# A change to a kernel

A Trainium2 kernel in raw Bass. Each change is traced through the code before it is run; then its result is given, and at the end why.

## The inputs

From the reference program:

~~~python
kernel_name = 'mk_gnn_ffn_d1_gnn_r8_e6a30b'
~~~

The reference program's inputs, by name, type and shape:

~~~text
x: float32 [6250, 256]
src: int32 [200000]
dst: int32 [200000]
L0_gnn_W: float32 [256, 256]
L0_gnn_b: float32 [256]
L0_ffn_W_gat: float32 [256, 16]
L0_ffn_att_src: float32 [4, 4]
L0_ffn_att_dst: float32 [4, 4]
L0_ffn_b_gat: float32 [16]
L0_ffn_ln_gamma: float32 [16]
L0_ffn_ln_beta: float32 [16]
L0_ffn_W1: float32 [4, 256, 512]
L0_ffn_b1: float32 [4, 512]
L0_ffn_W2: float32 [4, 512, 256]
L0_ffn_b2: float32 [4, 256]
L0_ffn_edge_index: int32 [2, 131072]
~~~

## The kernel

This version passes the check below. Parts that the changes do not touch are left out, as marked.

~~~python
import concourse.bass as bass
from concourse import mybir
from concourse.alu_op_type import AluOpType as ALU
from contextlib import ExitStack
F32 = mybir.dt.float32
BF16 = mybir.dt.bfloat16
I32 = mybir.dt.int32
ACT = mybir.ActivationFunctionType
AX = mybir.AxisListType
P = 128
KEY_BIAS = 0x10000000
FIELD = 0x1FFF
LOW_BITS = 7
EPS = 1e-5
NEG = -3.0e38
def sort_plan(width, by_column):
    steps, cur = [], 0
    levels = LOW_BITS + (width - 1).bit_length()
    def negated(k, t):
        g = t >> (k - LOW_BITS)
        return g % 2 == 0 and g != (width - 1) >> (k - LOW_BITS)
    def sign_changes(k):
        c = 1 << (k - 1 - LOW_BITS)
        change = [negated(k - 1, t) != negated(k, t) for t in range(width)]
        whole = 0
        while (whole + 1) * 4 * c <= width and change[whole * 4 * c:(whole + 1) * 4 * c] == [False] * c + [True] * 2 * c + [False] * c:
            whole += 1
        runs, t = [], whole * 4 * c
        while t < width:
            end = t
            while end < width and change[end]:
                end += 1
            if end > t:
                runs.append((t, end))
            t = max(end, t + 1)
        return c, whole, runs
    def add(kind, *what):
        nonlocal cur
        steps.append((kind, cur, *what))
        if kind != "flip":
            cur ^= 1
    for k in range(1, LOW_BITS + 1):
        for j in range(k - 1, -1, -1):
            add("low", 1 << j, j == k - 1)
    for k in range(LOW_BITS + 1, levels + 1):
        add("turn", "F")
        add("flip", *sign_changes(k))
        for j in range(k - LOW_BITS - 1, -1, -1):
            add("high", 1 << j)
        add("turn", "T")
        for j in range(LOW_BITS - 1, -1, -1):
            add("low", 1 << j, False)
    if by_column:
        add("turn", "F")
    return steps, cur
FIRST_W, SECOND_W, ROUTE_W = 512, 1088, 1088
PLANS = {"first": sort_plan(FIRST_W, True), "second": sort_plan(SECOND_W, True), "route": sort_plan(ROUTE_W, False)}
WIDTHS = {"first": FIRST_W, "second": SECOND_W, "route": ROUTE_W}
TURNS = {net: [s for s in PLANS[net][0] if s[0] == "turn"] for net in PLANS}
def gnn_ffn_kernel(nc, x, src, dst, gnn_W, gnn_b, W_gat, att_src, att_dst, b_gat, ln_gamma, ln_beta,
                   W1, b1, W2, b2, edge_index, out):
    N, D = x.shape
    E1 = src.shape[0]
    E2 = edge_index.shape[1]
    EXP, _, HID = W1.shape
    HEADS = att_src.shape[0]
    FEAT = HEADS * EXP
    ROW = FEAT + 2 * HEADS
    DX = D + ROW
    WX = DX + ROW
    NX = DX + 6
    KC = D // P
    FC = HID // P
    NB = -(-N // P)
    NBP = NB + 1
    TAIL = N - (NB - 1) * P
    CHUNKS = 2
    RAW_W = (500, 1101)
    MORE = 64
    C_E = (P * RAW_W[0], P * 1024 + MORE * (RAW_W[1] - 1024))
    C_COUNTED = (C_E[0], P * RAW_W[1])
    C_W = (FIRST_W, SECOND_W)
    assert sum(C_E) == E1
    WIN = 2
    G = WIN * P
    RING = 8
    PRING = 3
    ROWS_RING = 16
    RELEASE = 5
    LOADS = 4
    C_WINS = [-(-e // G) for e in C_E]
    C_STEPS = [w + NB - 1 for w in C_WINS]
    WIN_FROM, STEP_FROM = (0, C_WINS[0]), (0, C_STEPS[0])
    WINS, STEPS = sum(C_WINS), sum(C_STEPS)
    halves = lambda n: [(0, n)] if n <= 300 else [(0, n // 2), (n // 2, n)]
    STEP_PARTS = [halves(n) for n in C_STEPS]
    WIN_PARTS = [halves(n) for n in C_WINS]
    LAYS = [[(0, 0), (1, 0)] + [(stage, h) for h in range(len(STEP_PARTS[c])) for stage in (2, 3)]
            + [(4, h) for h in range(len(WIN_PARTS[c]))] for c in range(CHUNKS)]
    LAY_MAX = max(b - a for parts in STEP_PARTS + WIN_PARTS for a, b in parts)
    E2_W = E2 // P
    HQ = 10
    DIGITS_FROM, DIGITS_END = 64, 24
    ROUTE_MARKS = 98
    MARKS = NB
    GG = EXP - 1
    CHT = 4
    NCH = NB // CHT
    REST = NB - NCH * CHT
    GW = -(-(E2 + P * MARKS) // (P * GG * NCH))
    HCOLS = E2_W
    TG = GW * GG * NCH
    BLOCK_WAITS = 9
    NS = FEAT + HEADS
    NC = NS + HEADS + 1
    ctx = ExitStack()
    with ctx:
        dram = lambda n, s, d=F32: nc.dram_tensor(n, s, d, kind="Internal").ap()
        brow_d = dram("brow_d", (3, WX), BF16)
        keys2_d = dram("keys2_d", (P * ROUTE_W,), I32)
        h_d = dram("h_d", (NBP * P, DX))
        xT_d = dram("xT_d", (P, NBP, KC * P))
        tab_d = dram("tab_d", (P * NBP, ROW))
        y_d = dram("y_d", (NB * P, EXP, D))
        sums_d = dram("sums_d", (P * TG, ROW))
        def sb(name, shape, dt=F32):
            return ctx.enter_context(nc.sbuf_tensor(name, shape, dt))
        def sem(name):
            return ctx.enter_context(nc.semaphore(name))
        BLOCKS = {net: -(-WIDTHS[net] // P) for net in WIDTHS}
        T_W = {net: BLOCKS[net] * P for net in WIDTHS}
        SORT_AREA = max(2 * T_W["route"] + 2 * E2_W + FIRST_W * 2 + 2 * RAW_W[1] + C_STEPS[1] + 2 * HCOLS + STEPS, 11460)
        big = sb("big", [P, NBP * NX + SORT_AREA])
        nodes = big[:, 0:NBP * NX]
        nodes3 = nodes.rearrange("p (n c) -> p n c", c=NX)
        node_stats = nodes3[:, :, DX:NX]
        o = NBP * NX
        sortbuf = {net: [big[:, o:o + T_W[net]], big[:, o + T_W["route"]:o + T_W["route"] + T_W[net]]] for net in T_W}
        o += 2 * T_W["route"]
        r_src = big[:, o:o + E2_W].bitcast(I32)
        r_dst = big[:, o + E2_W:o + 2 * E2_W].bitcast(I32)
        o += 2 * E2_W
        key2 = big[:, o - 2 * E2_W:o - 2 * E2_W + TG + 1].bitcast(I32)
        raw_at = o
        edge_rows = big[:, raw_at:raw_at + 2 * FIRST_W + 2 * RAW_W[1]]
        ROWS_AT = (0, 2 * FIRST_W)
        rows_raw, cols_raw = [], []
        for c in range(CHUNKS):
            rows_raw.append(big[:, o:o + RAW_W[c]].bitcast(I32))
            cols_raw.append(big[:, o + (FIRST_W, RAW_W[1])[c]:o + (FIRST_W, RAW_W[1])[c] + RAW_W[c]].bitcast(I32))
            o += 2 * (FIRST_W, RAW_W[1])[c]
        tile_rows = [edge_rows[:, ROWS_AT[c]:ROWS_AT[c] + C_W[c]] for c in range(CHUNKS)]
        tile_cols = [edge_rows[:, ROWS_AT[c] + (FIRST_W, RAW_W[1])[c]:ROWS_AT[c] + (FIRST_W, RAW_W[1])[c] + C_W[c]].bitcast(I32)
                     for c in range(CHUNKS)]
        block_over = big[:, o:o + C_STEPS[1]]
        o += C_STEPS[1]
        dig_hi, dig_lo = big[:, o:o + HCOLS], big[:, o + HCOLS:o + 2 * HCOLS]
        o += 2 * HCOLS
        block_base = big[:, o:o + STEPS]
        o += STEPS
        assert o <= NBP * NX + SORT_AREA
        area = [NBP * NX]
        def over(*shape):
            size = 1
            for d in shape:
                size *= d
            columns = big[:, area[0]:area[0] + size]
            area[0] += size
            if len(shape) == 1:
                return columns
            if len(shape) == 2:
                return columns.rearrange("p (a b) -> p a b", a=shape[0])
            return columns.rearrange("p (a b c) -> p a b c", a=shape[0], b=shape[1])
        edge_ring = over(GG, GW, ROW)
        head_row = over(ROW)
        gat_slot = over(GG, GW).bitcast(I32)
        b_first, b_in, b_reset = over(GW), over(GW), over(GW)
        e_blk = over(GW, HEADS)
        m_run = over(GW + 1, HEADS)
        expo = over(GW, 2 * HEADS)
        keep = over(GW, HEADS)
        carry_dst, carry_sum = over(HEADS), over(NS)
        tails = over(4, NS)
        spill_lo = over(P)
        spill_hi = over(NB, NC)
        carried = over(NB, NC)
        m_carried, m_node = over(NB, HEADS), over(NB, HEADS)
        shares = over(2, NB, HEADS)
        row_vals = over(NC)
        nsum = over(NB, ROW)
        nw = [over(NB * FEAT) for _ in range(3)]
        nv = [over(NB) for _ in range(14)]
        score = [over(NB) for _ in range(EXP)]
        rank = [over(NB) for _ in range(EXP)]
        den = over(NB, HEADS)
        gate = over(EXP, NB)
        assert area[0] <= NBP * NX + SORT_AREA
        gathered = sb("gathered", [P, RING, WIN, DX])
        flat = gathered[:, :, :, :].rearrange("p r t c -> p (r t c)")
        hidden = flat[:, 0:2 * FC * CHT * P].rearrange("p (s f c) -> p s f c", s=2, f=FC)
        mid = sb("mid", [P, RING * WIN * P])
        onehot = mid[:, :].rearrange("p (r t c) -> p r t c", r=RING, t=WIN)
        junk = sb("junk", [P, RAW_W[1]], BF16)
        yst = mid[:, :].rearrange("p (s n c) -> p s n c", s=2, n=CHT)
        step_iota = sb("step_iota", [P, C_STEPS[1]])
        xn = flat[:, 0:4 * D].rearrange("p (u c) -> p u c", u=2)
        xT = flat[:, 4 * D:8 * D].rearrange("p (u c) -> p u c", u=2)
        hst = flat[:, 8 * D:8 * D + 4 * DX].rearrange("p (u t c) -> p u t c", u=2, t=2)
        wraw = flat[:, 8 * D + 4 * DX:10 * D + 4 * DX].rearrange("p (k c) -> p k c", k=KC)
        wt = flat[:, 10 * D + 4 * DX:10 * D + 4 * DX + KC * WX].rearrange("p (k c) -> p k c", k=KC)
        mark_iota = sb("mark_iota", [P, ROUTE_MARKS], I32)
        node_iota = sb("node_iota", [P, 64])
        step_rows = sb("step_rows", [P, ROWS_RING, WIN])
        split_all = sb("split_all", [P, P])
        ident = sb("ident", [P, P])
        iota_c = sb("iota_c", [P, P])
        tri = sb("tri", [P, P])
        ones = sb("ones", [P, P])
        iota_i = sb("iota_i", [P, 1], I32)
        bits = sb("bits", [P, 1], I32)
        sign = sb("sign", [P, 1])
        thr = sb("thr", [P, NBP])
        signsum = sb("signsum", [P, CHUNKS, NBP])
        zero_bf = sb("zero_bf", [P, P], BF16)
        oh_hi = sb("oh_hi", [P, HQ, 64], BF16)
        oh_lo = sb("oh_lo", [P, HQ, P], BF16)
        digit_axis = sb("digit_axis", [P, P])
        late = sb("late", [P, CHT * KC * P + NBP * ROW])
        wait_tab = late[0:1, 0:STEPS].bitcast(I32)
        ring_tab = late[32:33, 0:STEPS].bitcast(I32)
        node_tab = late[64:65, 0:STEPS].bitcast(I32)
        free_tab = late[96:97, 0:WINS].bitcast(I32)
        row_tab = late[0:1, STEPS:2 * STEPS].bitcast(I32)
        window_of = late[:, 2 * STEPS:2 * STEPS + LAY_MAX]
        assert 2 * STEPS + LAY_MAX <= CHT * KC * P + NBP * ROW
        xc = late[:, 0:CHT * KC * P].rearrange("p (n c) -> p n c", n=CHT)
        table = late[:, CHT * KC * P:].rearrange("p (n f) -> p n f", f=ROW)
        small = sb("small", [P, 16])
        small_i = sb("small_i", [P, 5], I32)
        end_idx = sb("end_idx", [P, 64], I32)
        histo = sb("histo", [P, 3, 65])
        last_row = sb("last_row", [P, P])
        edge_idx = sb("edge_idx", [P, TG], I32)
        starts = sb("starts", [P, TG + 1])
        inside = sb("inside", [P, TG + 1])
        stats = sb("stats", [P, NBP, 6])
        mv = sb("mv", [P, NBP, 2])
        std = sb("std", [P, NBP])
        rstd = sb("rstd", [P, NBP])
        brow = mid[0:1, 1216:1216 + 2 * WX].rearrange("p (a c) -> p a c", a=2)
        brow_parts = late[0:1, 0:3 * WX // 2].bitcast(BF16).rearrange("p (a c) -> p a c", a=3)
        bias3 = sb("bias3", [3, WX], BF16)
        ones_bf = sb("ones_bf", [3, P], BF16)
        bcol = sb("bcol", [P, KC])
        wg = sb("wg", [P, KC, ROW])
        att_w = sb("att_w", [P, KC, FEAT])
        att = sb("att", [P, 2, FEAT])
        gpar = sb("gpar", [P, 3, FEAT])
        weights = sb("weights", [P, EXP * (KC * HID + FC * D)])
        w1s = weights[:, 0:EXP * KC * HID].rearrange("p (e k f) -> p e k f", e=EXP, k=KC)
        w2s = weights[:, EXP * KC * HID:].rearrange("p (e k f) -> p e k f", e=EXP, k=FC)
        b1s = sb("b1s", [P, EXP, FC])
        b2s = sb("b2s", [1, EXP, D])
        tails_t = step_iota[0:NS, 0:4 * P].rearrange("p (a c) -> p a c", a=4)
        run_m = sb("run_m", [NS, P + 1])
        run_s = sb("run_s", [NS, P + 1])
        run_e = sb("run_e", [NS, 2, P])
        BANK_NODES = 512 // NC
        SPILL_PARTS = [(a, min(a + BANK_NODES, NB), at) for a, at in zip(range(0, NB, BANK_NODES), (6, 7, 0))]
        head_node = sb("head_node", [P, 2])
        head_i = sb("head_i", [P, 3], I32)
        ps = ctx.enter_context(nc.psum_tensor("ps", [P, 8 * 512], F32))
        bank = lambda b: ps[:, b * 512:(b + 1) * 512]
        h_banks = [ps[:, b * 512:(b + 2) * 512].rearrange("p (t c) -> p t c", t=2) for b in (2, 6)]
        ps_step = [bank(2 + j)[:, 0:DX] for j in range(PRING)]
        ps_hist = bank(6)[:, 0:64]
        ps_iota = bank(5)[:, 0:P]
        ps_tab = [bank(1), bank(7)]
        S = {}
        def s(name):
            if name not in S:
                S[name] = sem(name)
            return S[name]
        raw_in, w_in, w2_in = [s("raw_in0"), s("raw_in1")], s("w_in"), s("w2_in")
        X_PARTS = (0, 16, 32, 50)
# ... lines 286 to 299 left out
        tiles_ready, rows_ready, landed, slot_free = s("tiles_ready"), s("rows_ready"), s("landed"), s("slot_free")
        rows_in = [s(f"rows_in{j}") for j in range(RING)]
        onehot_ready, step_done, step_added = s("onehot_ready"), s("step_done"), s("step_added")
        digits_in, digit_ready, digit_done = s("digits_in"), s("digit_ready"), s("digit_done")
# ... lines 304 to 324 left out
        PAIR = 2 * EXP * D
        fin_slot = ([weights[:, q * PAIR:(q + 1) * PAIR] for q in range(EXP * (KC * HID + FC * D) // PAIR)]
                    + [flat[:, q * PAIR:(q + 1) * PAIR] for q in range(RING * WIN * D // PAIR)])
        fin_slot = [a.rearrange("p (t e c) -> p t e c", t=2, e=EXP) for a in fin_slot]
        FR = len(fin_slot)
        PAIRS = NB // 2
        assert PAIRS % FR == 0 and NB % 2 == 1
        fin_in = [s(f"fin_in{j}") for j in range(FR)]
        UNITS = NBP // 2
        FIRST_STEPS, FIRST_OUT = PLANS["first"]
        F_TURNS = len(TURNS["first"])
        EARLY_SIGNS, LAY_FROM = 36, F_TURNS - len(LAYS[0])
        def units_between(turn):
            level, to_low = divmod(turn, 2)
            if to_low:
                return 1 if level >= 3 else 0
            return 2 if level >= 5 else 1
# ... lines 342 to 346 left out
        STAT_FIRST, STAT_TILES = 16, 4
        stat_tiles = lambda gap: range(min(STAT_FIRST + STAT_TILES * gap, NBP), min(STAT_FIRST + STAT_TILES * (gap + 1), NBP))
        NORM_PARTS = X_PARTS
        VAR_GAP = {-(-(NORM_PARTS[m + 1] - STAT_FIRST) // STAT_TILES): m for m in (1, 2)}
        COST = {"low": 1.37, "high": 1.35, "flip": 0.5, "lay": 1.2, "tiles": 5.0, "keys": 4.0, "save": 0.3, "flags": 9.0}
        def place(entries, first, last):
            total = sum(COST.get(entry[0], 0.7) for _, entry in entries)
            where, at, spent = [], first, 0.0
            for net, entry in entries:
                at = max(at, first + int((last - first - 8) * spent / total))
                if entry[0] == "turn":
                    where.append((at, net, ("begin", *entry[1:])))
# ... lines 359 to 364 left out
                spent += COST.get(entry[0], 0.7)
            assert at <= last
            return where
        second = [("second", ("keys",))] + [("second", st) for st in PLANS["second"][0]]
        for n, lay in enumerate(LAYS[1]):
            second.insert(len(second) - 8 + n, ("second", ("lay", n)))
        second.append(("second", ("tiles",)))
        route = [("route", ("keys",))] + [("route", st) for st in PLANS["route"][0]] + [("route", ("save",)), ("route", ("flags",))]
        SIDE = place(second, RING, C_STEPS[0] - 20)
        SIDE += place(route, SIDE[-1][0] + 2, STEPS - 24)
        DVE_AT, PE_AT, ACT_AT = ([[] for _ in range(STEPS)] for _ in range(3))
        for at, net, entry in SIDE:
            if entry[0] in ("begin", "lay"):
                PE_AT[at - 3].append((net, entry))
            if entry[0] in ("begin", "save"):
                ACT_AT[at + 1].append((net, entry))
            DVE_AT[at].append((net, entry))
        chunk_of = lambda k: int(k >= STEP_FROM[1])
        load_start = lambda k: max(k // LOADS * LOADS, STEP_FROM[chunk_of(k)])
        starts_load = lambda k: load_start(k) == k
        load_count = lambda k: min(k // LOADS * LOADS + LOADS, STEP_FROM[chunk_of(k)] + C_STEPS[chunk_of(k)]) - k
        digit_steps = STEPS - DIGITS_END - DIGITS_FROM
        first_digit = lambda k: min(max(k - DIGITS_FROM, 0), digit_steps) * HCOLS // digit_steps
        digits_of = lambda k: range(first_digit(k), first_digit(k + 1))
        block = ctx.enter_context(nc.Block())
        @block.sync
        def _(sp):
            for c in range(1):
                sp.dma_start(rows_raw[0], src[0:C_E[0]].rearrange("(p t) -> p t", p=P)).then_inc(raw_in[0], 16)
                sp.dma_start(cols_raw[0], dst[0:C_E[0]].rearrange("(p t) -> p t", p=P)).then_inc(raw_in[0], 16)
            def load_x(m):
                a, b = X_PARTS[m], min(X_PARTS[m + 1], NB - 1)
                sp.dma_start(nodes3[:, a:b, 0:D], x[a * P:b * P, :].rearrange("(n p) c -> p n c", p=P)).then_inc(x_in[m], 16)
            load_x(0)
            sp.dma_start(wraw[:, :, :], gnn_W.rearrange("(k p) c -> p k c", p=P)).then_inc(w_in, 16)
            sp.dma_start(brow[:, 0, 0:D], gnn_b.rearrange("(a c) -> a c", a=1)).then_inc(w_in, 16)
            sp.dma_start(bcol[:, :], gnn_b.rearrange("(k p) -> p k", p=P), allow_slow_non_contiguous=True).then_inc(w_in, 16)
            sp.dma_start(wg[:, :, 0:FEAT], W_gat.rearrange("(k p) f -> p k f", p=P)).then_inc(wg_in, 16)
            for q, a in enumerate((att_src, att_dst)):
                sp.dma_start(att[:, q, :], a.rearrange("(o h) e -> o (h e)", o=1).to_broadcast([P, FEAT])).then_inc(wg_in, 16)
            load_x(1)
            sp.wait_ge(consts, 1)
            load_x(2)
            sp.dma_start(nodes3[0:TAIL, NB - 1, 0:D], x[(NB - 1) * P:N, :]).then_inc(x_in[2], 16)
            for raw, edges in ((rows_raw[1], src), (cols_raw[1], dst)):
                split = C_E[0] + P * 1024
                sp.dma_start(raw[:, 0:1024], edges[C_E[0]:split].rearrange("(p t) -> p t", p=P)).then_inc(raw_in[1], 16)
                sp.dma_start(raw[0:MORE, 1024:RAW_W[1]], edges[split:E1].rearrange("(p t) -> p t", p=MORE)).then_inc(raw_in[1], 16)
            e2 = edge_index.rearrange("a (p t) -> a p t", p=P)
            sp.dma_start(r_src, e2[0]).then_inc(raw2_in, 16)
            sp.dma_start(r_dst, e2[1]).then_inc(raw2_in, 16)
            for q, a in enumerate((b_gat, ln_gamma, ln_beta)):
                sp.dma_start(gpar[:, q, :], a.rearrange("(o f) -> o f", o=1).to_broadcast([P, FEAT])).then_inc(w2_in, 16)
            for e in range(EXP):
                sp.dma_start(w1s[:, e, :, :], W1[e].rearrange("(k p) f -> p k f", p=P)).then_inc(w2_in, 16)
                sp.dma_start(w2s[:, e, :, :], W2[e].rearrange("(k p) f -> p k f", p=P)).then_inc(w2_in, 16)
                sp.dma_start(b1s[:, e, :], b1[e].rearrange("(f p) -> p f", p=P), allow_slow_non_contiguous=True).then_inc(w2_in, 16)
            sp.wait_ge(bias_split, 1)
            sp.dma_start(brow_d.rearrange("(o a) c -> o a c", o=1), brow_parts[:, :, :]).then_inc(bias_stored, 16)
            sp.wait_ge(bias_stored, 16)
            sp.dma_start(bias3[:, :], brow_d[:, :]).then_inc(bias_in, 16)
            sp.dma_start(b2s[:, :, :], b2.rearrange("(o e) c -> o e c", o=1)).then_inc(w2_in, 16)
            h_u = h_d.rearrange("(u t p) c -> p u t c", t=2, p=P)
            def store_h(u, par):
                sp.wait_ge(h_copied, u + 1)
                sp.dma_start(h_u[:, bass.ds(u, 1), :, :].rearrange("p o t c -> p (o t) c"),
                             hst[:, par, :, :]).then_inc(h_stored[par], 16)
            with sp.Fori(0, UNITS // 2) as i:
                for par in range(2):
                    store_h(2 * i + par, par)
            store_h(UNITS - 1, 0)
            def note_window(i, j):
                sp.wait_ge(rows_in[j], 32 * i + 32)
                sp.sem_inc(landed, 1)
            def free_window(w):
                steps = sp.value_load(free_tab[0:1, bass.ds(w, 1)], min_val=1, max_val=STEPS)
                sp.wait_ge(step_done, steps)
                sp.sem_inc(slot_free, 1)
            sp.wait_ge(tab_ready, 1)
            for w in range(RING):
                note_window(0, w)
                if w >= RELEASE:
                    free_window(w - RELEASE)
            turn_over = (WIN_FROM[1] + RELEASE) // RING
            with sp.Fori(1, turn_over) as i:
                for j in range(RING):
                    note_window(i, j)
                    free_window(i * RING + j - RELEASE)
            for j in range(RING):
                w = turn_over * RING + j
                note_window(turn_over, j)
                if w - RELEASE == WIN_FROM[1]:
                    sp.wait_ge(tab_ready, 2)
                free_window(w - RELEASE)
            with sp.Fori(turn_over + 1, WINS // RING) as i:
                for j in range(RING):
                    note_window(i, j)
                    free_window(i * RING + j - RELEASE)
            for j in range(WINS % RING):
                note_window(WINS // RING, j)
                free_window(WINS - WINS % RING + j - RELEASE)
            sp.wait_ge(table_ready, 1)
            sp.dma_start(tab_d.rearrange("(p n) f -> p n f", p=P), table[:, :, :]).then_inc(table_stored, 16)
            def store_xT(u, par):
                sp.wait_ge(xT2_ready, u + 1)
                sp.dma_start(xT_d[:, bass.ds(2 * u, 2), :], xT[:, par, :].rearrange("p (t c) -> p t c", t=2)).then_inc(xT_stored[par], 16)
            with sp.Fori(0, UNITS // 2) as i:
                for par in range(2):
                    store_xT(2 * i + par, par)
            store_xT(UNITS - 1, 0)
            for par in range(2):
                sp.wait_ge(xT_stored[par], 16 * (UNITS // 2 + 1 - par))
            def load_chunk(start, tiles):
                sp.dma_start(xc[:, 0:tiles, :], xT_d[:, bass.ds(start, tiles), :]).then_inc(xc_in, 16)
            def expert_outputs(i, start, tiles, next_start, blocks):
                for e in range(EXP):
                    if e == EXP - 1 and next_start is not None:
                        sp.wait_ge(up_done, (i + 1) * EXP * FC)
                        load_chunk(next_start, CHT)
                    sp.wait_ge(y_copied, EXP * i + e + 1)
                    sp.dma_start(y_d[bass.ds(start * P, tiles * P), e, :].rearrange("(n p) c -> p n c", p=P),
                                 yst[:, e % 2, 0:tiles, :]).then_inc(y_stored[e % 2], 16)
                    if blocks and e < GG:
                        k = (i - 1) * GG + e
                        sp.wait_ge(block_summed, k + 1)
                        sp.dma_start(sums_d.rearrange("(p t) f -> p t f", p=P)[:, bass.ds(k * GW, GW), :],
                                     edge_ring[:, e, :, :]).then_inc(block_stored[e], 16)
            load_chunk(NCH * CHT, REST)
            expert_outputs(0, NCH * CHT, REST, 0, False)
            with sp.Fori(1, NCH) as i:
                expert_outputs(i, (i - 1) * CHT, CHT, i * CHT, True)
            expert_outputs(NCH, (NCH - 1) * CHT, CHT, None, True)
            for e in range(2):
                sp.wait_ge(y_stored[e], 16 * (NCH + 1) * EXP // 2)
            def load_final(q, j):
                sp.dma_start(fin_slot[j].rearrange("p t e c -> p t (e c)"),
                             y_d[bass.ds(q * 2 * P, 2 * P), :, :].rearrange("(t p) e c -> p t (e c)", p=P)).then_inc(fin_in[j], 16)
            def store_final(q):
                sp.wait_ge(fin_step, 2 * EXP * (q + 1))
                sp.dma_start(out[bass.ds(q * 2 * P, 2 * P), :].rearrange("(t p) c -> p t c", p=P),
                             nodes[:, bass.ds(q * 2 * NX, 2 * NX)].rearrange("p (t c) -> p t c", t=2)[:, :, 0:D]).then_inc(fin_out, 16)
            for j in range(FR):
                load_final(j, j)
            with sp.Fori(0, PAIRS // FR - 1) as i:
                for j in range(FR):
                    store_final(i * FR + j)
                    load_final((i + 1) * FR + j, j)
            for j in range(FR):
                store_final(PAIRS - FR + j)
                if j == 0:
                    sp.dma_start(fin_slot[0][0:TAIL, 0, :, :], y_d[(NB - 1) * P:N, :, :]).then_inc(fin_in[0], 16)
            sp.wait_ge(fin_step, (2 * PAIRS + 1) * EXP)
            sp.dma_start(out[(NB - 1) * P:N, :], nodes[0:TAIL, (NB - 1) * NX:(NB - 1) * NX + D]).then_inc(fin_out, 16)
            sp.wait_ge(fin_out, 16 * (PAIRS + 1))
        @block.gpsimd
        def _(pool):
            nc.gpsimd.memset(nodes[:, (NB - 1) * NX:NBP * NX], 0.0).then_inc(consts, 1)
            nc.gpsimd.memset(ident[:, :], 0.0).then_inc(consts, 1)
            nc.gpsimd.memset(tri[:, :], 1.0).then_inc(consts, 1)
            pool.wait_ge(consts, 3)
            nc.gpsimd.affine_select(out=ident[:, :], in_=ident[:, :], compare_op=ALU.not_equal, fill=1.0, base=0,
                                    pattern=[[-1, P]], channel_multiplier=1).then_inc(consts, 1)
            nc.gpsimd.affine_select(out=tri[:, :], in_=tri[:, :], compare_op=ALU.is_ge, fill=0.0, base=0,
                                    pattern=[[1, P]], channel_multiplier=-1).then_inc(consts, 1)
            nc.gpsimd.memset(ones[:, :], 1.0).then_inc(consts, 1)
            nc.gpsimd.memset(zero_bf[:, :], 0.0).then_inc(consts, 1)
            nc.gpsimd.iota(iota_i[:, :], [[0, 1]], base=0, channel_multiplier=1).then_inc(consts, 1)
            nc.gpsimd.iota(iota_c[:, :], [[1, P]], base=0, channel_multiplier=0,
                           allow_small_or_imprecise_dtypes=True).then_inc(consts, 1)
            nc.gpsimd.iota(thr[:, :], [[-P, NBP]], base=0, channel_multiplier=0,
                           allow_small_or_imprecise_dtypes=True).then_inc(consts, 1)
            nc.gpsimd.iota(step_iota[:, :], [[1, C_STEPS[1]]], base=0, channel_multiplier=0,
                           allow_small_or_imprecise_dtypes=True).then_inc(consts, 1)
            nc.gpsimd.iota(mark_iota[:, :], [[1, ROUTE_MARKS]], base=0, channel_multiplier=ROUTE_MARKS).then_inc(consts, 1)
            nc.gpsimd.iota(node_iota[:, :], [[P, 64]], base=0, channel_multiplier=1,
                           allow_small_or_imprecise_dtypes=True).then_inc(consts, 1)
            nc.gpsimd.memset(ones_bf[:, :], 1.0).then_inc(consts, 1)
            def normalise(u):
                par = u % 2
                pool.wait_ge(norm1_ready, sum(2 * u >= a for a in NORM_PARTS[:-1]))
                if u >= 2:
                    pool.wait_ge(xn_turned, u - 1)
                for t in range(2):
                    b = 2 * u + t
                    last = nc.gpsimd.tensor_scalar(xn[:, par, t * D:(t + 1) * D], nodes[:, b * NX:b * NX + D],
                                                   mv[:, b, 0:1], rstd[:, b:b + 1], ALU.subtract, ALU.mult)
                last.then_inc(xn_ready, 1)
            pool.wait_ge(wt_copied, 1)
            nc.gpsimd.tensor_copy(brow_parts[:, 0, :], brow[:, 0, :]).then_inc(bias_ready, 1)
            pool.wait_ge(bias_ready, 1)
            nc.gpsimd.tensor_tensor(brow[:, 1, :], brow[:, 0, :], brow_parts[:, 0, :], ALU.subtract).then_inc(bias_ready, 1)
            pool.wait_ge(bias_ready, 2)
            nc.gpsimd.tensor_copy(brow_parts[:, 1, :], brow[:, 1, :]).then_inc(bias_ready, 1)
            pool.wait_ge(bias_ready, 3)
            nc.gpsimd.tensor_tensor(brow[:, 0, :], brow[:, 1, :], brow_parts[:, 1, :], ALU.subtract).then_inc(bias_ready, 1)
            pool.wait_ge(bias_ready, 4)
            nc.gpsimd.tensor_copy(brow_parts[:, 2, :], brow[:, 0, :]).then_inc(bias_split, 1)
            for u in range(UNITS):
                normalise(u)
            for t in range(2):
                pool.wait_ge(h_stored[t], 16 * (UNITS // 2 + 1 - t))
            for c in range(CHUNKS):
                pool.wait_ge(tiles_ready, c + 1)
                for w in range(C_WINS[c]):
                    n = WIN_FROM[c] + w
                    if n >= RING:
                        pool.wait_ge(slot_free, n - RING + 1)
                    for t in range(WIN):
                        at = WIN * w + t
                        nc.gpsimd.indirect_dma_start(
                            gathered[:, n % RING, t, :], None, h_d[:, :],
                            bass.IndirectOffsetOnAxis(ap=tile_cols[c][:, at:at + 1], axis=0)).then_inc(rows_in[n % RING], 16)
            pool.wait_ge(table_stored, 16)
            pool.wait_ge(slot_ready, 1)
            nc.gpsimd.indirect_dma_start(
                head_row, None, tab_d[:, :], bass.IndirectOffsetOnAxis(ap=head_i[:, 0:1], axis=0)).then_inc(head_in, 16)
            def gather_block(i, g, first):
                pool.wait_ge(slot_ready, GG * i + g + 2)
                if not first:
                    pool.wait_ge(block_stored[g], 16 * i)
                pool.sem_inc(gathers_begun, 1)
                for q in range(GW):
                    nc.gpsimd.indirect_dma_start(
                        edge_ring[:, g, q, :], None, tab_d[:, :],
                        bass.IndirectOffsetOnAxis(ap=gat_slot[:, g, q:q + 1], axis=0)).then_inc(gat_in[g], 16)
            for g in range(GG):
                gather_block(0, g, True)
            with pool.Fori(1, NCH) as i:
                for g in range(GG):
                    gather_block(i, g, False)
            for g in range(GG):
                pool.wait_ge(block_stored[g], 16 * NCH)
            pool.wait_ge(ends_ready, 1)
            for n in range(NB):
                nc.gpsimd.indirect_dma_start(
                    nsum[:, n, :], None, sums_d[:, :],
                    bass.IndirectOffsetOnAxis(ap=end_idx[:, n:n + 1], axis=0)).then_inc(node_sums_in, 16)
        @block.scalar
        def _(act):
            turns_done = [0]
            def turn_copies(net, cur, way):
                to = sortbuf[net][1 - cur]
                act.wait_ge(turned, 2 * turns_done[0] + 1)
                turns_done[0] += 1
# ... lines 609 to 619 left out
            def count_signs(q):
                c, b = divmod(q, NBP)
                if q == 0 or q == NBP:
                    act.wait_ge(raw_in[c], 32 * (c + 1))
                    act.wait_ge(consts, 16)
                if q:
                    act.wait_ge(sums_ready, q)
                nc.scalar.activation(junk[:, 0:RAW_W[c]], rows_raw[c], ACT.Sign, bias=thr[:, b:b + 1],
                                     accum_out=signsum[:, c, b:b + 1]).then_inc(sums_ready, 1)
            def deviations(m):
                a, b = NORM_PARTS[m], NORM_PARTS[m + 1]
                act.wait_ge(var1_ready, m + 1)
                nc.scalar.activation(std[:, a:b], mv[:, a:b, 1], ACT.Sqrt).then_inc(std1_ready, 1)
            def copy_xT(u):
                act.wait_ge(xn_turned, u + 1)
                if u >= 2:
                    act.wait_ge(h_done, u - 1)
                nc.scalar.activation(xT[:, u % 2, :], bank(4 + u % 2), ACT.Copy).then_inc(xT_ready, 1)
            def copy_h(u):
                par = u % 2
                act.wait_ge(h_done, u + 1)
                if u >= 2:
                    act.wait_ge(h_stored[par], 8 * (u - par))
                nc.scalar.activation(nodes3[:, 2 * u:2 * u + 2, D:DX], h_banks[par][:, :, DX:WX], ACT.Copy)
                nc.scalar.activation(hst[:, par, :, :], h_banks[par][:, :, 0:DX], ACT.Copy).then_inc(h_copied, 1)
            def unit(u):
                copy_xT(u)
                if u:
                    copy_h(u - 1)
# ... lines 649 to 671 left out
            def reload_keys():
                act.wait_ge(keys2_ready, 1)
                out_keys = sortbuf["route"][PLANS["route"][1]].bitcast(I32)
                act.dma_start(keys2_d[0:P * 1024].rearrange("(b q p) -> q b p", q=P, p=P),
                              out_keys[:, 0:1024].rearrange("q (b p) -> q b p", p=P)).then_inc(keys2_stored, 16)
                act.dma_start(keys2_d[P * 1024:P * ROUTE_W].rearrange("(q p) -> q p", p=P),
                              out_keys[0:ROUTE_W - 1024, 1024:1024 + P]).then_inc(keys2_stored, 16)
                act.wait_ge(keys2_stored, 32)
                halo = bass.AP(tensor=keys2_d.tensor, offset=0, ap=[[TG, P], [1, TG + 1]])
                act.dma_start(key2, halo).then_inc(keys2_in, 16)
            rows_at = [None]
            def rows_of_step(k):
                if k == STEP_FROM[1]:
                    act.wait_ge(tab_ready, 2)
                if k >= ROWS_RING:
                    act.wait_ge(onehot_ready, k - ROWS_RING + 1)
                if starts_load(k):
                    n = load_count(k)
                    rows_at[:] = nc.values_load_multi_w_load_instructions(
                        row_tab[0:1, k:k + n], engines=(mybir.EngineType.Activation,), min_val=0, max_val=ROWS_AT[1] + C_W[1] - WIN,
                        skip_runtime_bounds_check_because="the table holds clamped columns")[1]
                nc.scalar.activation(step_rows[:, k % ROWS_RING, :], edge_rows[:, bass.ds(rows_at[k - load_start(k)], WIN)], ACT.Copy).then_inc(rows_ready, 1)
            def digit(q):
                if q >= HQ:
                    act.wait_ge(digit_done, q + 1 - HQ)
                nc.scalar.activation(oh_hi[:, q % HQ, :], digit_axis[:, 0:64], ACT.Sign, bias=dig_hi[:, q:q + 1])
                nc.scalar.activation(oh_lo[:, q % HQ, :], digit_axis[:, :], ACT.Sign, bias=dig_lo[:, q:q + 1]).then_inc(digit_ready, 1)
            AHEAD = 8
# ... lines 700 to 718 left out
            def copy_xT2(u, par, first):
                act.wait_ge(xn2_turned, u + 1)
                if not first:
                    act.wait_ge(xT_stored[par], 8 * (u - par))
                nc.scalar.activation(xT[:, par, :], bank(4 + par), ACT.Copy).then_inc(xT2_ready, 1)
# ... lines 724 to 757 left out
        def _(pe):
# ... lines 759 to 779 left out
            def turn_x(u, par, ready, turned_x, first, until):
                pe.wait_ge(ready, u + 1)
                if not first:
                    pe.wait_ge(until, u - 1)
                for t in range(2 * KC):
                    last = nc.tensor.transpose(bank(4 + par)[:, t * P:(t + 1) * P], xn[:, par, t * P:(t + 1) * P], ident[:, :])
                last.then_inc(turned_x, 1)
            def multiply_h(u, par, first):
                pe.wait_ge(xT_ready, u + 1)
                if not first:
                    pe.wait_ge(h_copied, u - 1)
                for t in range(2):
                    o = h_banks[par][:, t, 0:WX]
                    for k in range(KC):
                        at = (t * KC + k) * P
                        nc.tensor.matmul(o, xT[:, par, at:at + P], wt[:, k, :], start=(k == 0), stop=False)
                    last = nc.tensor.matmul(o, ones_bf[:, :], bias3[:, :], start=False, stop=True)
                last.then_inc(h_done, 1)
# ... lines 798 to 837 left out
            def unit(u):
                turn_x(u, u % 2, xn_ready, xn_turned, u < 2, xT_ready)
                if u == 1:
                    pe.wait_ge(bias_in, 16)
                if u:
                    multiply_h(u - 1, (u - 1) % 2, u < 3)
# ... lines 844 to 854 left out
            def step(k):
                if k == STEP_FROM[1]:
                    pe.wait_ge(tab_ready, 2)
                windows = pe.value_load(wait_tab[0:1, k:k + 1], min_val=1, max_val=WINS)
                slot = pe.value_load(ring_tab[0:1, k:k + 1], min_val=0, max_val=(RING - 1) * WIN * DX)
                pe.wait_ge(onehot_ready, k + 1)
                if k >= PRING:
                    pe.wait_ge(step_added, k + 1 - PRING)
                pe.wait_ge(landed, windows)
                for t in range(WIN):
                    last = nc.tensor.matmul(ps_step[k % PRING], onehot[:, k % RING, t, :], flat[:, bass.ds(slot + t * DX, DX)],
                                            start=(t == 0), stop=(t == WIN - 1))
                last.then_inc(step_done, 1)
            def digit(q):
                pe.wait_ge(digit_ready, q + 1)
                nc.tensor.matmul(ps_hist, oh_lo[:, q % HQ, :], oh_hi[:, q % HQ, :], start=False, stop=False).then_inc(digit_done, 1)
# ... lines 871 to 889 left out
            def expert_chunk(i, tiles, first):
                T = tiles * P
# ... lines 892 to 925 left out
        def _(dve):
            V = nc.vector
            n = [0]
            def done(ins):
                n[0] += 1
                ins.then_inc(vec, 1)
                dve.wait_ge(vec, n[0])
            turns_done = [0]
            def sort_step(net, which):
# ... lines 935 to 947 left out
                elif kind == "low":
# ... lines 949 to 954 left out
                    V.tensor_tensor(tlo, lo, hi, ALU.min)
                    done(V.tensor_tensor(thi, lo, hi, ALU.max))
                elif kind == "high":
                    d, = what
                    whole = width // (2 * d) * 2 * d
                    last = None
                    if whole:
# ... lines 962 to 964 left out
                        V.tensor_tensor(tlo, lo, hi, ALU.min)
                        last = V.tensor_tensor(thi, lo, hi, ALU.max)
                    pairs_left = max(width - whole - d, 0)
                    if pairs_left:
                        lo, hi = frm[:, whole:whole + pairs_left], frm[:, whole + d:whole + d + pairs_left]
                        V.tensor_tensor(to[:, whole:whole + pairs_left], lo, hi, ALU.min)
                        last = V.tensor_tensor(to[:, whole + d:whole + d + pairs_left], lo, hi, ALU.max)
                    alone = whole + pairs_left, min(whole + d, width)
                    if alone[0] < alone[1]:
                        last = V.tensor_copy(to[:, alone[0]:alone[1]], frm[:, alone[0]:alone[1]])
                    done(last)
            def turn_begin():
                dve.sem_inc(sort_ready, 1)
            def turn_end(net, cur, way):
                to = sortbuf[net][1 - cur]
                turns_done[0] += 1
                dve.wait_ge(turned, 2 * turns_done[0])
                if net == "first":
                    done(V.tensor_copy(to[:, 256:512], bank(1)[:, 0:256]))
                dve.wait_ge(turn_copied, turns_done[0])
            def layer_stats():
                dve.wait_ge(stats_in, C_STEPS[1] + 1)
                for b in range(NBP):
                    last = V.bn_aggr(mv[:, b, :], node_stats[:, b, :])
                done(last)
                done(V.tensor_scalar_add(mv[:, :, 1], mv[:, :, 1], EPS))
                dve.sem_inc(var_ready, 1)
# ... lines 992 to 1017 left out
            def chunk_tiles(c):
                net = ("first", "second")[c]
                at = PLANS[net][1]
                width = C_W[c]
                srt, oth = sortbuf[net][at].bitcast(I32)[:, 0:width], sortbuf[net][1 - at].bitcast(I32)[:, 0:width]
                done(V.tensor_scalar(oth, srt, 13, FIELD, ALU.logical_shift_right, ALU.bitwise_and))
                V.tensor_copy(tile_rows[c], oth)
                done(V.tensor_scalar(srt, srt, FIELD, None, ALU.bitwise_and))
                done(V.tensor_scalar_min(tile_cols[c], srt, N - 1))
                dve.sem_inc(tiles_ready, 1)
            def lay_steps(c, n):
# ... lines 1029 to 1049 left out
                elif stage == 1:
                    done(V.tensor_copy(small[0:NB, 4:5], tab[0:NB, 2:3]))
                    done(V.tensor_scalar(block_over[0:NB, 0:C_STEPS[c]], step_iota[0:NB, 0:C_STEPS[c]], small[0:NB, 4:5], None, ALU.is_ge))
                    dve.sem_inc(steps_ready, 1)
                elif stage == 2:
# ... lines 1055 to 1057 left out
                elif stage == 3:
                    w = window_of[:, 0:b - a]
                    done(V.scalar_tensor_tensor(out=w, in0=step_iota[:, a:b], scalar=1.0, in1=tab[:, 0:b - a], op0=ALU.mult, op1=ALU.subtract))
                    done(V.tensor_scalar(w, w, float(C_WINS[c] - 1), float(WIN_FROM[c]), ALU.min, ALU.add))
                    V.tensor_scalar_add(wait_tab[:, k], w[0:1, :], 1.0)
                    V.tensor_scalar(row_tab[:, k], w[0:1, :], float(WIN), float(ROWS_AT[c] - WIN * WIN_FROM[c]), ALU.mult, ALU.add)
                    done(V.tensor_copy(ring_tab[:, k], w[32:33, :]))
                    done(V.tensor_scalar(ring_tab[:, k], ring_tab[:, k], RING - 1, None, ALU.bitwise_and))
                    done(V.tensor_scalar(ring_tab[:, k], ring_tab[:, k], float(WIN * DX), None, ALU.mult))
                    if half == len(STEP_PARTS[c]) - 1:
                        wins = C_WINS[c]
                        done(V.tensor_scalar(block_over[0:NB, 0:wins], step_iota[0:NB, 0:wins], small[0:NB, 9:10], None, ALU.is_ge))
                    dve.sem_inc(steps_ready, 1)
                else:
                    wins = slice(WIN_FROM[c] + a, WIN_FROM[c] + b)
                    done(V.scalar_tensor_tensor(out=free_tab[:, wins], in0=step_iota[96:97, a:b], scalar=float(STEP_FROM[c] + 1),
                                                in1=tab[96:97, 0:b - a], op0=ALU.add, op1=ALU.add))
                    if b == C_WINS[c]:
                        end = WIN_FROM[c] + b
                        done(V.memset(free_tab[:, end - 1:end], STEP_FROM[c] + C_STEPS[c]))
                    dve.sem_inc(steps_ready, 1)
                    if b == C_WINS[c]:
                        dve.sem_inc(tab_ready, 1)
            def attention_weights():
                dve.wait_ge(wg_in, 48)
                for q in range(2):
                    done(V.tensor_tensor(att_w[:, :, :], wg[:, :, 0:FEAT], att[:, q, :].unsqueeze(1).to_broadcast([P, KC, FEAT]), ALU.mult))
                    last = V.tensor_reduce(wg[:, :, FEAT + q * HEADS:FEAT + (q + 1) * HEADS],
                                           att_w[:, :, :].rearrange("p k (h e) -> p k h e", h=HEADS), axis=AX.X, op=ALU.add)
                    if q == 0:
                        done(last)
                last.then_inc(wg_ready, 1)
            def centre_weights():
                dve.wait_ge(wg_summed, 1)
                V.scalar_tensor_tensor(out=wg[:, :, :], in0=bank(6)[:, 0:ROW].unsqueeze(1).to_broadcast([P, KC, ROW]), scalar=-1.0 / D,
                                       in1=wg[:, :, :], op0=ALU.mult, op1=ALU.add).then_inc(wg_ready, 1)
            def tile_stats(tiles):
                last = None
                for b in tiles:
                    last = V.bn_stats(stats[:, b, :], nodes[:, b * NX:b * NX + D])
                return last
            def variances(m):
                a, b = NORM_PARTS[m], NORM_PARTS[m + 1]
                V.tensor_scalar_add(mv[:, a:b, 1], mv[:, a:b, 1], EPS).then_inc(var1_ready, 1)
            def deviations(m):
                a, b = NORM_PARTS[m], NORM_PARTS[m + 1]
                dve.wait_ge(std1_ready, m + 1)
                V.reciprocal(rstd[:, a:b], std[:, a:b]).then_inc(norm1_ready, 1)
# ... lines 1106 to 1152 left out
            def route_keys():
                f0 = sortbuf["route"][0]
                s0 = f0.bitcast(I32)
                V.memset(s0[:, E2_W:T_W["route"]], KEY_BIAS | 0x63FFDFFF)
                done(V.scalar_tensor_tensor(out=r_src, in0=r_dst, scalar=14, in1=r_src,
                                            op0=ALU.logical_shift_left, op1=ALU.bitwise_or))
                V.tensor_scalar(s0[:, 0:E2_W], r_src, KEY_BIAS | 0x2000, None, ALU.bitwise_or)
                marks = s0[0:MORE, E2_W:E2_W + ROUTE_MARKS]
                done(V.scalar_tensor_tensor(out=marks, in0=mark_iota[0:MORE, :], scalar=14, in1=mark_iota[0:MORE, :],
                                            op0=ALU.logical_shift_left, op1=ALU.bitwise_or))
                done(V.tensor_scalar(marks, marks, KEY_BIAS, None, ALU.bitwise_or))
                done(V.tensor_scalar(f0, f0, sign[:, 0:1], None, ALU.mult))
# ... lines 1165 to 1180 left out
            def spread(k):
                dve.wait_ge(rows_ready, k + 1)
                if k >= RING:
                    dve.wait_ge(step_done, k + 1 - RING)
                V.scalar_tensor_tensor(out=onehot[:, k % RING, :, :], in0=ps_iota.unsqueeze(1).to_broadcast([P, WIN, P]),
                                       scalar=block_base[:, k:k + 1],
                                       in1=step_rows[:, k % ROWS_RING, :].unsqueeze(2).to_broadcast([P, WIN, P]),
                                       op0=ALU.add, op1=ALU.is_equal).then_inc(onehot_ready, 1)
            nodes_at, last_col = [None], [None]
            def block_stats(k):
                dve.wait_ge(step_added, k + 1)
                V.bn_stats(nodes[:, bass.ds(last_col[0] + DX, 6)], nodes[:, bass.ds(last_col[0], D)]).then_inc(stats_in, 1)
# ... lines 1193 to 1206 left out
            def over_features(a):
                return a.unsqueeze(2).to_broadcast([P, NBP, ROW])
# ... lines 1209 to 1257 left out
            def normalise(u, par, first):
                if not first:
                    dve.wait_ge(xn2_turned, u - 1)
                for t in range(2):
                    last = V.tensor_scalar(xn[:, par, t * D:(t + 1) * D], nodes[:, bass.ds((2 * u + t) * NX, D)],
                                           mv[:, bass.ds(2 * u + t, 1), 0:1].rearrange("p a b -> p (a b)"),
                                           rstd[:, bass.ds(2 * u + t, 1)], ALU.subtract, ALU.mult)
                last.then_inc(xn2_ready, 1)
# ... lines 1266 to 1276 left out
            V.tensor_tensor(end_idx[:, :], ends_at, node_iota[:, :], ALU.add).then_inc(ends_ready, 1)
            V.tensor_reduce(small[:, 0:1], starts[:, 0:TG], axis=AX.X, op=ALU.max)
            done(V.tensor_reduce(small[:, 1:2], starts[:, 1:TG + 1], axis=AX.X, op=ALU.max))
            V.tensor_scalar(small[:, 2:3], small[:, 0:1], NEG, None, ALU.mult)
            V.tensor_scalar(small[:, 3:4], small[:, 0:1], -1.0, 1.0, ALU.mult, ALU.add)
# ... lines 1282 to 1292 left out
            def router_block(i, g, more):
                k = i * GG + g
                waits = [0]
                def after(ins):
                    waits[0] += 1
                    ins.then_inc(block_steps, 1)
                    dve.wait_ge(block_steps, k * BLOCK_WAITS + waits[0])
# ... lines 1300 to 1311 left out
                after(V.tensor_tensor(e_blk, e_blk, rows[:, :, FEAT:FEAT + HEADS], ALU.add))
                after(V.scalar_tensor_tensor(out=e_blk, in0=e_blk, scalar=0.2, in1=e_blk, op0=ALU.mult, op1=ALU.max))
                for h in range(HEADS):
                    last = V.tensor_tensor_scan(m_run[:, 1:GW + 1, h], b_reset, e_blk[:, :, h], m_run[:, 0, h:h + 1], ALU.add, ALU.max)
                after(last)
                V.tensor_tensor(expo[:, :, 0:HEADS], e_blk, m_run[:, 1:GW + 1, :], ALU.subtract)
# ... lines 1318 to 1345 left out
            done(V.tensor_copy(tails_t[:, :, :].rearrange("p a c -> p (a c)"), bank(4)[0:NS, :]))
            done(V.tensor_tensor_scan(run_m[:, 1:P + 1], tails_t[:, 2, :], tails_t[:, 1, :], NEG, ALU.add, ALU.max))
            V.tensor_tensor(run_e[:, 0, :], tails_t[:, 1, :], run_m[:, 1:P + 1], ALU.subtract)
            V.tensor_tensor(run_e[:, 1, :], run_m[:, 0:P], run_m[:, 1:P + 1], ALU.subtract).then_inc(run_expo, 1)
# ... lines 1350 to 1370 left out
            over_f = lambda a: a.unsqueeze(2).to_broadcast([P, NB, FEAT])
            done(V.tensor_tensor(m_node, nsum[:, :, NS:ROW], m_carried, ALU.max))
            V.tensor_tensor(shares[:, 0, :, :], nsum[:, :, NS:ROW], m_node, ALU.subtract)
            V.tensor_tensor(shares[:, 1, :, :], m_carried, m_node, ALU.subtract).then_inc(share_expo, 1)
# ... lines 1375 to 1407 left out
            for a in range(EXP):
                for b in range(a + 1, EXP):
                    done(V.tensor_tensor(nv[0], score[a], score[b], ALU.is_ge))
                    V.tensor_tensor(rank[b], rank[b], nv[0], ALU.add)
                    done(V.tensor_tensor(rank[a], rank[a], nv[0], ALU.subtract))
            V.tensor_tensor(nv[0], score[0], score[1], ALU.max)
            done(V.tensor_tensor(nv[1], score[2], score[3], ALU.max))
            done(V.tensor_tensor(nv[0], nv[0], nv[1], ALU.max))
            done(V.scalar_tensor_tensor(out=nv[12], in0=rank[0], scalar=1.0, in1=score[0], op0=ALU.is_equal, op1=ALU.mult))
            for e in range(1, EXP):
# ... lines 1418 to 1428 left out
            def combine(q, j, n_in, rows, tiles):
                dve.wait_ge(fin_in[j], 16 * n_in)
                for e in range(EXP):
                    for t in range(tiles):
                        if e:
                            dve.wait_ge(fin_step, q * 2 * EXP + (e - 1) * tiles + t + 1)
                        x1 = nodes[0:rows, bass.ds((2 * q + t) * NX, D)]
                        V.scalar_tensor_tensor(out=x1, in0=fin_slot[j][0:rows, t, e, :], scalar=gate[0:rows, e, bass.ds(2 * q + t, 1)],
                                               in1=x1, op0=ALU.mult, op1=ALU.add).then_inc(fin_step, 1)
# ... lines 1438 to 1441 left out
_INS = ["x", "src", "dst", "L0_gnn_W", "L0_gnn_b", "L0_ffn_W_gat", "L0_ffn_att_src", "L0_ffn_att_dst", "L0_ffn_b_gat",
        "L0_ffn_ln_gamma", "L0_ffn_ln_beta", "L0_ffn_W1", "L0_ffn_b1", "L0_ffn_W2", "L0_ffn_b2", "L0_ffn_edge_index"]
def kernel(**inputs):
# ... lines 1445 to 1450 left out
    for name in _INS:
        a = _np.ascontiguousarray(inputs[name])
        arrays[f"in_{name}"] = a
        args.append(nc.dram_tensor(f"in_{name}", a.shape, _mybir.dt.from_np(a.dtype), kind="ExternalInput").ap())
    shape = inputs["x"].shape
    out = nc.dram_tensor("out_0", shape, _mybir.dt.float32, kind="ExternalOutput").ap()
# ... lines 1457 to 1460 left out
~~~

## The check

Each version is built for the chip and then run in the instruction-level simulator with its race detector on. The run must end, and the outputs must be finite and agree with the reference within bounds. A version can fail by a data race, a semaphore race, a deadlock, NaN or inf, wrong values, a read of memory that it has not written, or a refusal by the build. The simulator fills memory that was never written with NaN and refuses most reads of bytes that still belong to an earlier tile.

## Change 1, to the kernel above

~~~diff
--- before.py
+++ after.py
@@ -81,12 +81,12 @@
     C_COUNTED = (C_E[0], P * RAW_W[1])
     C_W = (FIRST_W, SECOND_W)
     assert sum(C_E) == E1
-    WIN = 2
+    WIN = 4
     G = WIN * P
-    RING = 8
+    RING = 4
     PRING = 3
     ROWS_RING = 16
-    RELEASE = 5
+    RELEASE = 3
     LOADS = 4
     C_WINS = [-(-e // G) for e in C_E]
     C_STEPS = [w + NB - 1 for w in C_WINS]
@@ -202,7 +202,7 @@
         onehot = mid[:, :].rearrange("p (r t c) -> p r t c", r=RING, t=WIN)
         junk = sb("junk", [P, RAW_W[1]], BF16)
         yst = mid[:, :].rearrange("p (s n c) -> p s n c", s=2, n=CHT)
-        step_iota = sb("step_iota", [P, C_STEPS[1]])
+        step_iota = sb("step_iota", [P, max(C_STEPS[1], 4 * P)])
         xn = flat[:, 0:4 * D].rearrange("p (u c) -> p u c", u=2)
         xT = flat[:, 4 * D:8 * D].rearrange("p (u c) -> p u c", u=2)
         hst = flat[:, 8 * D:8 * D + 4 * DX].rearrange("p (u t c) -> p u t c", u=2, t=2)
@@ -434,7 +434,7 @@
                     store_h(2 * i + par, par)
             store_h(UNITS - 1, 0)
             def note_window(i, j):
-                sp.wait_ge(rows_in[j], 32 * i + 32)
+                sp.wait_ge(rows_in[j], 16 * WIN * i + 16 * WIN)
                 sp.sem_inc(landed, 1)
             def free_window(w):
                 steps = sp.value_load(free_tab[0:1, bass.ds(w, 1)], min_val=1, max_val=STEPS)
@@ -533,7 +533,7 @@
                            allow_small_or_imprecise_dtypes=True).then_inc(consts, 1)
             nc.gpsimd.iota(thr[:, :], [[-P, NBP]], base=0, channel_multiplier=0,
                            allow_small_or_imprecise_dtypes=True).then_inc(consts, 1)
-            nc.gpsimd.iota(step_iota[:, :], [[1, C_STEPS[1]]], base=0, channel_multiplier=0,
+            nc.gpsimd.iota(step_iota[:, 0:C_STEPS[1]], [[1, C_STEPS[1]]], base=0, channel_multiplier=0,
                            allow_small_or_imprecise_dtypes=True).then_inc(consts, 1)
             nc.gpsimd.iota(mark_iota[:, :], [[1, ROUTE_MARKS]], base=0, channel_multiplier=ROUTE_MARKS).then_inc(consts, 1)
             nc.gpsimd.iota(node_iota[:, :], [[P, 64]], base=0, channel_multiplier=1,
~~~

### Trace

1. The diff in order.
 - WIN 2→4, RING 8→4, RELEASE 5→3: touches G, window and step counts, `gathered`, `onehot`, `step_rows`, `rows_in`, `slot_free` and the step tables.
 - `step_iota` becomes max(C_STEPS[1], 512) wide.
 - `note_window` waits for 16·WIN·(i+1).
 - The iota fills only columns 0:C_STEPS[1].

2. Counts. C_E is (64000, 136000), and G=512 gives C_WINS (125, 266). The 50 in X_PARTS matches NBP, so NB=49; C_STEPS is (173, 314), STEPS 487, WINS 391. Before, these were (250, 532), (298, 580), 878 and 782.

3. Do the buffers still fit their views? RING·WIN stays 16, so `gathered` and `mid` keep their sizes. `step_rows` grows 128 bytes per partition while `step_iota` shrinks from 580 to 512 words. The other tables shrink. `tails_t` takes `step_iota[0:NS, 0:4*P]`; 314 would be short, 512 fits. Its full copy from `bank(4)[0:NS, :]` writes columns 314..511 before the scans read them. Printed lay reads end at C_STEPS[c]. Closed.

4. Column indices. `at = WIN * w + t` ends at 499 of 512 for chunk 0 and 1063 of 1088 for chunk 1, the same extent as before. `row_tab` is 4w plus ROWS_AT minus 4·WIN_FROM, giving 0 for w=0 and ROWS_AT[1] for w=125. `ring_tab` is (w & 3)·4·DX, maximum 12·DX, equal to the `value_load` maximum.

5. Gather semaphores. Four DMAs add 64 to a slot's `rows_in`. Window 0 waits 64; window 128 (slot 0, i=32) waits 2112; window 390 (slot 2, i=97) waits 6272. Each is the full count. The Trainium skill warns that partial counts from overlapping DMAs can meet a wait; here a slot's next four are issued only after `slot_free`, so only complete groups satisfy it.

6. SP's release loop. The prologue notes 0..3 and frees 0. `turn_over` = (125+3)//4 = 32. Fori(1, 32) ends noting 124..127 and freeing 121..124, all chunk 0. At w=128, w-3=125 equals WIN_FROM[1], so `tab_ready` 2 precedes the first chunk-1 free. The next loop covers 132..387; the tail notes 388..390 and frees 385..387. Pool's window 390 needs `slot_free` 387, and the final count is 388. Can it cycle? Window w needs w-4 freed, which follows noting w-1; that gather needs only w-5 freed. No cycle.

7. Layout pieces. `halves` gives one part for 173, 125 and 266, and two of 157 for 314. LAYS[1] drops from 8 to 7 entries; `second.insert(len(second) - 8 + n, ...)` still places them in order before the last sorting steps. The single stage 4 meets `b == C_WINS[c]` and raises `tab_ready`.

8. One-hot ring. `spread(k)` waits for `step_done` k-3, meaning step k-4 complete, before overwriting slot k%4. PE side work for DVE slot `at` sits at PE slot at-3, so `spread(at)` needs only step at-4. That matches with no slack if spread is not issued further ahead. The DVE loop and the lag of add_step are left out, so this is not proved.

9. Compressed schedule. The second sort must fit RING=4 to 153, formerly 8 to 278. It has 28 initial lows, 11 merge levels and 23 turns, about 6.5 steps per turn. Begin at ≥4 keeps at-3 nonnegative. The turn spacing in place is left out; moderate spacing fits because `at` catches up to the proportional position.

10. Does ACT read chunk-1 rows before `tile_rows[1]`? The tiles come no later than slot 153. `rows_of_step(173)` waits for `onehot_ready` 158, so spread 157 has been issued after them. Spread 157 completes later on the FIFO Vector queue, and the `done` after the `tile_rows` copy waits on a later instruction. The margin equals the old 283 against 278.

11. Digits. digit_steps falls from 790 to 399. HCOLS is E2_W = 131072 // 128 = 1024, so about 2.6 digits per slot. HQ=10 covers about four slots, the distance between ACT slot at+1 and PE slot at-3. If ACT is held further ahead of PE, a cycle could form; the exact loop order is left out, and PE can advance on spreads already made.

12. Load groups restart at 173: `load_count(172)`=1 and `load_count(173)`=3, inside each table. A PSUM group is four matmuls, start on t=0 and stop on t=3, in its own bank.

13. The printed accounting is consistent. The riskiest new access is the overwrite of `onehot[:, k % 4]`, closed by the `step_done` wait in `spread`. Remaining risk is a deadlock between side work, digits and the shorter ring, or the placement assertion. The forecast is a pass, with deadlock as the main alternative.

Verdict before the run: it passes the check (chance of passing: 69 in 100).

### Result

The version passed the check. It also gave the right result on a Trainium2 chip.

## Why change 1 passed

A near version failed with a semaphore race:

~~~text
SemaphoreRace: SP (I-120) waits for semaphore $139 rows_in0 >= 32, which can be met by Pool (I-912) (incremented it to 16), Pool (I-915) (incremented it to 32) and also by Pool (I-918) (incremented it to 48), Pool (I-921) (incremented it to 64): on hardware the wait may pass after either.
~~~

From that version to this one:

~~~diff
--- before.py
+++ after.py
@@ -435,5 +435,5 @@
             store_h(UNITS - 1, 0)
             def note_window(i, j):
-                sp.wait_ge(rows_in[j], 32 * i + 32)
+                sp.wait_ge(rows_in[j], 16 * WIN * i + 16 * WIN)
                 sp.sem_inc(landed, 1)
             def free_window(w):
~~~

The easiest place to break is the pairing of Pool's gathers with SP's count. Pool issues one `indirect_dma_start` per `t in range(WIN)`, each adding 16 to `rows_in[n % RING]`. With `WIN = 4`, a window adds 64. The code's `sp.wait_ge(rows_in[j], 16 * WIN * i + 16 * WIN)` asks for exactly that: 64 for window 0, 2112 for window 128, 6272 for window 390. Pool refills a slot only after `slot_free`, so increments of two windows of one slot never mix.

The near version kept `32 * i + 32`, right only for two gathers per window. Its message shows four Pool increments on `rows_in0` (I-912, I-915, I-918, I-921, to 64) against SP's wait for 32 (I-120): any two may meet it. The deciding rule is in the message and in the Trainium skill's DMA page: DMAs in flight on one semaphore finish independently, so only the full count proves that all have landed. An early `sem_inc(landed, 1)` would likely let PE multiply rows not yet gathered; not run.

The ring also stays live: with `RELEASE = 3` and `RING = 4`, SP frees w-4 after noting w-1, just what the gather of w needs. `RING * WIN` remains 16, so the views of `gathered` and `mid` keep their sizes.

The trace in hindsight. The forecast was right. Step 5 decided it: 64 per window, with 64, 2112 and 6272 as the waits, and reuse held back by `slot_free`. The near run confirms that this is the line that matters. Step 6 closes the release cycle.

Steps 8, 9 and 11 rested on left-out loops and on the body of `place`. Step 11 took the digit distance from the offsets of side work, which the printed lines do not establish for digits, and did not weigh `AHEAD = 8`. The pass settles its doubts about a deadlock and the placement assertion for this build. Step 13 ranked the `onehot` overwrite as riskiest, though the near fault lay in the count checked in step 5.

To carry over. When a change alters how many DMAs fill one ring slot, recompute every wait on that slot's semaphore as 16 times the DMAs per fill times the number of fills, and check that the next fill is issued only after the slot is freed.
